# Vector engine rework: group scores of the second router by the eight-way maximum, and new places for the search constants and the layer-1 score-matrix copies

A Trainium2 kernel in raw Bass, reviewed for correctness before it was run.

## The reference

~~~python
import numpy as np
import jax
import jax.numpy as jnp
def _softmax(x, axis=-1):
    return jax.nn.softmax(x, axis=axis)
def _gelu(x):
    return jax.nn.gelu(x, approximate=True)
def _silu(x):
    return jax.nn.silu(x)
def _sigmoid(x):
    return jax.nn.sigmoid(x)
def _layernorm(x, axis=-1, eps=1e-05):
    m = jnp.mean(x, axis=axis, keepdims=True)
    v = jnp.var(x, axis=axis, keepdims=True)
    return (x - m) / jnp.sqrt(v + eps)
def _scatter_add(tgt, idx, src, axis=0):
    return tgt.at[idx].add(src)
def _segment_sum(src, seg, n):
    return jax.ops.segment_sum(src, seg, n)
kernel_name = 'mk_xattn_ffn_d2_seqx_r8_94c3e8'
def setup_inputs(seed: int=0):
    np.random.seed(seed)
    _w = jnp.asarray
    def _rec_inputs():
        import jax
        import jax.numpy as jnp
        _rk = jax.random.key(seed)
        x = 0.0002279 + 0.9999 * jax.random.normal(jax.random.fold_in(_rk, 1), (2, 512, 128), jnp.float32)
        _lenS = 512 - jax.random.randint(jax.random.fold_in(_rk, 7), (2,), 0, max(1, 512 // 4) + 1, jnp.int32)
        _lenS2 = 77 - jax.random.randint(jax.random.fold_in(_rk, 8), (2,), 0, max(1, 77 // 4) + 1, jnp.int32)
        _ctx_1024P = jax.random.normal(jax.random.fold_in(_rk, 11), (2, 16, 128), jnp.float32)
        _ctx_1024c = jax.random.dirichlet(jax.random.fold_in(_rk, 511), 0.3 * jnp.ones((16,), jnp.float32), (2, 77))
        _ctx_1024t = jnp.einsum('bsk,bkd->bsd', _ctx_1024c, _ctx_1024P)
        _ctx_1024t = _ctx_1024t * jax.lax.rsqrt(jnp.mean(jnp.square(_ctx_1024t)) + 1e-12) * 0.953939
        ctx_1024 = -0.000392918 + 0.999932 * (_ctx_1024t + 0.3 * jax.random.normal(jax.random.fold_in(_rk, 611), (2, 77, 128), jnp.float32))
        fside_Bx16_0 = 0.119436 + 0.907674 * jax.random.normal(jax.random.fold_in(_rk, 12), (2, 16), jnp.float32)
        return (x, ctx_1024, fside_Bx16_0)
    x, ctx_1024, fside_Bx16_0 = _rec_inputs()
    def _L0_xattn_setup():
        import jax, jax.numpy as jnp
        import numpy as np
        DIM = 128
        HEADS = 16
        DIM_HEAD = 64
        INNER = HEADS * DIM_HEAD
        EPS = 1e-05
        def layernorm(x, w, b):
            mu = jnp.mean(x, axis=-1, keepdims=True)
            var = jnp.mean(jnp.square(x - mu), axis=-1, keepdims=True)
            return (x - mu) * jax.lax.rsqrt(var + EPS) * w + b
        key = jax.random.key(seed)
        ks = jax.random.split(key, 9)
        b, n1, n2 = (4, 512, 32)
        x = jax.random.normal(ks[0], (b, n1, DIM), dtype=jnp.float32)
        latents = jax.random.normal(ks[1], (b, n2, DIM), dtype=jnp.float32)
        shift = jax.random.normal(ks[2], (b, HEADS), dtype=jnp.float32)
        scale = jax.random.normal(ks[3], (b, HEADS), dtype=jnp.float32)
        s = 1.0 / np.sqrt(DIM)
        Wq = jax.random.normal(ks[4], (DIM, INNER), dtype=jnp.float32) * s
        Wkv = jax.random.normal(ks[5], (DIM, 2 * INNER), dtype=jnp.float32) * s
        Wout = jax.random.normal(ks[6], (INNER, DIM), dtype=jnp.float32) * (1.0 / np.sqrt(INNER))
        ln1_w = jnp.ones((DIM,), jnp.float32)
        ln1_b = jnp.zeros((DIM,), jnp.float32)
        ln2_w = jnp.ones((DIM,), jnp.float32)
        ln2_b = jnp.zeros((DIM,), jnp.float32)
        return {'x': x, 'latents': latents, 'shift': shift, 'scale': scale, 'ln1_w': ln1_w, 'ln1_b': ln1_b, 'ln2_w': ln2_w, 'ln2_b': ln2_b, 'Wq': Wq, 'Wkv': Wkv, 'Wout': Wout}
    _L0_xattn_all = _L0_xattn_setup()
    _L0_xattn_in = {k: v for k, v in _L0_xattn_all.items() if k in ('ln1_w', 'ln1_b', 'ln2_w', 'ln2_b', 'Wq', 'Wkv', 'Wout')}
    del _L0_xattn_all
    def _L0_ffn_setup():
        import jax, jax.numpy as jnp
        import numpy as np
        CAPACITY_FACTOR = 1.0
        key = jax.random.key(seed)
        ks = jax.random.split(key, 5)
        B, S, D, E, F = (2, 256, 128, 8, 512)
        x = jax.random.normal(ks[0], (B, S, D), dtype=jnp.float32)
        Ws = jax.random.normal(ks[1], (D, E), dtype=jnp.float32) * (1.0 / np.sqrt(D))
        bs = jnp.zeros((E,), dtype=jnp.float32)
        W1 = jax.random.normal(ks[2], (E, D, F), dtype=jnp.float32) * (1.0 / np.sqrt(D))
        b1 = jnp.zeros((E, F), dtype=jnp.float32)
        W2 = jax.random.normal(ks[3], (E, F, D), dtype=jnp.float32) * (1.0 / np.sqrt(F))
        b2 = jnp.zeros((E, D), dtype=jnp.float32)
        return {'x': x, 'Ws': Ws, 'bs': bs, 'W1': W1, 'b1': b1, 'W2': W2, 'b2': b2}
    _L0_ffn_all = _L0_ffn_setup()
    _L0_ffn_in = {k: v for k, v in _L0_ffn_all.items() if k in ('Ws', 'bs', 'W1', 'b1', 'W2', 'b2')}
    del _L0_ffn_all
    def _L1_xattn_setup():
        import jax, jax.numpy as jnp
        import numpy as np
        B, SQ, SK, D = (4, 256, 256, 128)
        key = jax.random.key(seed)
        ks = jax.random.split(key, 8)
        s = 1.0 / np.sqrt(D)
        return {'input_seq': jax.random.normal(ks[0], (B, SQ, D), jnp.float32), 'condition_seq': jax.random.normal(ks[1], (B, SK, D), jnp.float32), 'Wq': jax.random.normal(ks[2], (D, D), jnp.float32) * s, 'bq': jnp.zeros((D,), jnp.float32), 'Wk': jax.random.normal(ks[3], (D, D), jnp.float32) * s, 'bk': jnp.zeros((D,), jnp.float32), 'Wv': jax.random.normal(ks[4], (D, D), jnp.float32) * s, 'bv': jnp.zeros((D,), jnp.float32)}
    _L1_xattn_all = _L1_xattn_setup()
    _L1_xattn_in = {k: v for k, v in _L1_xattn_all.items() if k in ('Wq', 'bq', 'Wk', 'bk', 'Wv', 'bv')}
    del _L1_xattn_all
    def _L1_ffn_setup():
        import jax, jax.numpy as jnp
        import numpy as np
        from jax import lax
        B, S, H = (2, 128, 128)
        I = 64
        E = 32
        TOP_K = 4
        N_GROUP = 4
        TOPK_GROUP = 2
        SCALE = 2.5
        N_SHARED = 2
        SH_I = I * N_SHARED
        def _route(tokens, router_weight, router_bias):
            logits = tokens.astype(jnp.float32) @ router_weight.astype(jnp.float32).T
            scores = jax.nn.sigmoid(logits)
            sfc = scores + router_bias[None, :]
            T = tokens.shape[0]
            grp = sfc.reshape(T, N_GROUP, E // N_GROUP)
            group_scores = lax.top_k(grp, 2)[0].sum(-1)
            _, gidx = lax.top_k(group_scores, TOPK_GROUP)
            gmask = jax.nn.one_hot(gidx, N_GROUP, dtype=sfc.dtype).sum(1)
            smask = jnp.broadcast_to(gmask[:, :, None], (T, N_GROUP, E // N_GROUP)).reshape(T, E)
            tmp = jnp.where(smask > 0, sfc, 0.0)
            _, topk_idx = lax.top_k(tmp, TOP_K)
            topk_w = jnp.take_along_axis(scores, topk_idx, axis=1)
            topk_w = topk_w / (topk_w.sum(-1, keepdims=True) + 1e-20)
            topk_w = topk_w * SCALE
            return (topk_idx, topk_w)
        key = jax.random.key(seed)
        ks = jax.random.split(key, 10)
        std = 0.02
        return {'hidden_states': jax.random.normal(ks[0], (B, S, H), jnp.float32), 'router_weight': jax.random.normal(ks[1], (E, H), jnp.float32) * std, 'router_bias': jnp.zeros((E,), jnp.float32), 'gate_w': jax.random.normal(ks[2], (E, I, H), jnp.float32) * std, 'up_w': jax.random.normal(ks[3], (E, I, H), jnp.float32) * std, 'down_w': jax.random.normal(ks[4], (E, H, I), jnp.float32) * std, 'shared_gate_w': jax.random.normal(ks[5], (SH_I, H), jnp.float32) * std, 'shared_up_w': jax.random.normal(ks[6], (SH_I, H), jnp.float32) * std, 'shared_down_w': jax.random.normal(ks[7], (H, SH_I), jnp.float32) * std}
    _L1_ffn_all = _L1_ffn_setup()
    _L1_ffn_in = {k: v for k, v in _L1_ffn_all.items() if k in ('router_weight', 'router_bias', 'gate_w', 'up_w', 'down_w', 'shared_gate_w', 'shared_up_w', 'shared_down_w')}
    del _L1_ffn_all
    return {'x': x, 'ctx_1024': ctx_1024, 'fside_Bx16_0': fside_Bx16_0, 'L0_xattn_ln1_w': _L0_xattn_in['ln1_w'], 'L0_xattn_ln1_b': _L0_xattn_in['ln1_b'], 'L0_xattn_ln2_w': _L0_xattn_in['ln2_w'], 'L0_xattn_ln2_b': _L0_xattn_in['ln2_b'], 'L0_xattn_Wq': _L0_xattn_in['Wq'], 'L0_xattn_Wkv': _L0_xattn_in['Wkv'], 'L0_xattn_Wout': _L0_xattn_in['Wout'], 'L0_ffn_Ws': _L0_ffn_in['Ws'], 'L0_ffn_bs': _L0_ffn_in['bs'], 'L0_ffn_W1': _L0_ffn_in['W1'], 'L0_ffn_b1': _L0_ffn_in['b1'], 'L0_ffn_W2': _L0_ffn_in['W2'], 'L0_ffn_b2': _L0_ffn_in['b2'], 'L1_xattn_Wq': _L1_xattn_in['Wq'], 'L1_xattn_bq': _L1_xattn_in['bq'], 'L1_xattn_Wk': _L1_xattn_in['Wk'], 'L1_xattn_bk': _L1_xattn_in['bk'], 'L1_xattn_Wv': _L1_xattn_in['Wv'], 'L1_xattn_bv': _L1_xattn_in['bv'], 'L1_ffn_router_weight': _L1_ffn_in['router_weight'], 'L1_ffn_router_bias': _L1_ffn_in['router_bias'], 'L1_ffn_gate_w': _L1_ffn_in['gate_w'], 'L1_ffn_up_w': _L1_ffn_in['up_w'], 'L1_ffn_down_w': _L1_ffn_in['down_w'], 'L1_ffn_shared_gate_w': _L1_ffn_in['shared_gate_w'], 'L1_ffn_shared_up_w': _L1_ffn_in['shared_up_w'], 'L1_ffn_shared_down_w': _L1_ffn_in['shared_down_w']}
def reference(x, ctx_1024, fside_Bx16_0, L0_xattn_ln1_w, L0_xattn_ln1_b, L0_xattn_ln2_w, L0_xattn_ln2_b, L0_xattn_Wq, L0_xattn_Wkv, L0_xattn_Wout, L0_ffn_Ws, L0_ffn_bs, L0_ffn_W1, L0_ffn_b1, L0_ffn_W2, L0_ffn_b2, L1_xattn_Wq, L1_xattn_bq, L1_xattn_Wk, L1_xattn_bk, L1_xattn_Wv, L1_xattn_bv, L1_ffn_router_weight, L1_ffn_router_bias, L1_ffn_gate_w, L1_ffn_up_w, L1_ffn_down_w, L1_ffn_shared_gate_w, L1_ffn_shared_up_w, L1_ffn_shared_down_w):
    import jax
    import jax.numpy as jnp
    def _L0_xattn_ref(x, latents, shift, scale, ln1_w, ln1_b, ln2_w, ln2_b, Wq, Wkv, Wout):
        import jax, jax.numpy as jnp
        import numpy as np
        DIM = 128
        HEADS = 16
        DIM_HEAD = 64
        INNER = HEADS * DIM_HEAD
        EPS = 1e-05
        def layernorm(x, w, b):
            mu = jnp.mean(x, axis=-1, keepdims=True)
            var = jnp.mean(jnp.square(x - mu), axis=-1, keepdims=True)
            return (x - mu) * jax.lax.rsqrt(var + EPS) * w + b
        b = x.shape[0]
        xn = layernorm(x, ln1_w, ln1_b)
        ln = layernorm(latents, ln2_w, ln2_b)
        q = ln @ Wq
        kv = xn @ Wkv
        k, v = jnp.split(kv, 2, axis=-1)
        q = q.reshape(b, -1, HEADS, DIM_HEAD)
        k = k.reshape(b, -1, HEADS, DIM_HEAD)
        v = v.reshape(b, -1, HEADS, DIM_HEAD)
        q = q * (1.0 + scale[:, None, :, None]) + shift[:, None, :, None]
        attn_scale = DIM_HEAD ** (-0.5)
        qk = jnp.einsum('bihd,bjhd->bhij', q.astype(jnp.float32), k.astype(jnp.float32)) * attn_scale
        attn = jax.nn.softmax(qk, axis=-1).astype(v.dtype)
        out = jnp.einsum('bhij,bjhd->bihd', attn, v)
        out = out.reshape(b, -1, INNER)
        return out @ Wout
    def _L0_ffn_ref(x, Ws, bs, W1, b1, W2, b2):
        import jax, jax.numpy as jnp
        import numpy as np
        CAPACITY_FACTOR = 1.0
        B, S, D = x.shape
        E = Ws.shape[1]
        N = B * S
        k = int(CAPACITY_FACTOR * N / E)
        xf = x.reshape(N, D)
        route_prob = jax.nn.softmax(xf @ Ws + bs, axis=-1).T
        route_vals, routes = jax.lax.top_k(route_prob, k)
        xin = xf[routes]
        h = jax.nn.gelu(jnp.einsum('ekd,edf->ekf', xin, W1) + b1[:, None, :])
        out = jnp.einsum('ekf,efd->ekd', h, W2) + b2[:, None, :]
        out = out * route_vals[..., None]
        final = jnp.zeros((N, D), dtype=x.dtype).at[routes.reshape(-1)].add(out.reshape(-1, D))
        return final.reshape(B, S, D)
    def _L1_xattn_ref(input_seq, condition_seq, Wq, bq, Wk, bk, Wv, bv):
        import jax, jax.numpy as jnp
        import numpy as np
        B, SQ, SK, D = (4, 256, 256, 128)
        q = jnp.einsum('bsd,ed->bse', input_seq, Wq) + bq
        k = jnp.einsum('btd,ed->bte', condition_seq, Wk) + bk
        v = jnp.einsum('btd,ed->bte', condition_seq, Wv) + bv
        scores = jnp.einsum('bse,bte->bst', q, k)
        attn = jax.nn.softmax(scores, axis=-1)
        attended = jnp.einsum('bst,bte->bse', attn, v)
        return attended
    def _L1_ffn_ref(hidden_states, router_weight, router_bias, gate_w, up_w, down_w, shared_gate_w, shared_up_w, shared_down_w):
        import jax, jax.numpy as jnp
        import numpy as np
        from jax import lax
        B, S, H = (2, 128, 128)
        I = 64
        E = 32
        TOP_K = 4
        N_GROUP = 4
        TOPK_GROUP = 2
        SCALE = 2.5
        N_SHARED = 2
        SH_I = I * N_SHARED
        def _route(tokens, router_weight, router_bias):
            logits = tokens.astype(jnp.float32) @ router_weight.astype(jnp.float32).T
            scores = jax.nn.sigmoid(logits)
            sfc = scores + router_bias[None, :]
            T = tokens.shape[0]
            grp = sfc.reshape(T, N_GROUP, E // N_GROUP)
            group_scores = lax.top_k(grp, 2)[0].sum(-1)
            _, gidx = lax.top_k(group_scores, TOPK_GROUP)
            gmask = jax.nn.one_hot(gidx, N_GROUP, dtype=sfc.dtype).sum(1)
            smask = jnp.broadcast_to(gmask[:, :, None], (T, N_GROUP, E // N_GROUP)).reshape(T, E)
            tmp = jnp.where(smask > 0, sfc, 0.0)
            _, topk_idx = lax.top_k(tmp, TOP_K)
            topk_w = jnp.take_along_axis(scores, topk_idx, axis=1)
            topk_w = topk_w / (topk_w.sum(-1, keepdims=True) + 1e-20)
            topk_w = topk_w * SCALE
            return (topk_idx, topk_w)
        tokens = hidden_states.reshape(-1, H)
        topk_idx, topk_w = _route(tokens, router_weight, router_bias)
        gate_vals = jax.nn.silu(jnp.einsum('th,eih->tei', tokens, gate_w))
        up_vals = jnp.einsum('th,eih->tei', tokens, up_w)
        hidden_vals = gate_vals * up_vals
        expert_out = jnp.einsum('tei,ehi->teh', hidden_vals, down_w)
        sel = jnp.take_along_axis(expert_out, topk_idx[:, :, None], axis=1)
        mixed = (sel * topk_w[:, :, None].astype(sel.dtype)).sum(1)
        mixed = mixed.reshape(hidden_states.shape)
        sg = jax.nn.silu(jnp.einsum('bsh,ih->bsi', hidden_states, shared_gate_w))
        su = jnp.einsum('bsh,ih->bsi', hidden_states, shared_up_w)
        shared = jnp.einsum('bsi,hi->bsh', sg * su, shared_down_w)
        return mixed + shared
    x = x + _L0_xattn_ref(ctx_1024, _layernorm(x, axis=-1), fside_Bx16_0, fside_Bx16_0, L0_xattn_ln1_w, L0_xattn_ln1_b, L0_xattn_ln2_w, L0_xattn_ln2_b, L0_xattn_Wq, L0_xattn_Wkv, L0_xattn_Wout)
    x = x + _L0_ffn_ref(_layernorm(x, axis=-1), L0_ffn_Ws, L0_ffn_bs, L0_ffn_W1, L0_ffn_b1, L0_ffn_W2, L0_ffn_b2)
    x = x + _L1_xattn_ref(_layernorm(x, axis=-1), ctx_1024, L1_xattn_Wq, L1_xattn_bq, L1_xattn_Wk, L1_xattn_bk, L1_xattn_Wv, L1_xattn_bv)
    x = x + _L1_ffn_ref(_layernorm(x, axis=-1), L1_ffn_router_weight, L1_ffn_router_bias, L1_ffn_gate_w, L1_ffn_up_w, L1_ffn_down_w, L1_ffn_shared_gate_w, L1_ffn_shared_up_w, L1_ffn_shared_down_w)
    return x
_drawn_inputs = setup_inputs
def setup_inputs(seed=0):
    import zlib
    import numpy as np
    out = dict(_drawn_inputs(seed))
    spreads = {'L0_xattn_ln1_w': (1.0, 0.2),
     'L0_xattn_ln1_b': (0.0, 0.1),
     'L0_xattn_ln2_w': (1.0, 0.2),
     'L0_xattn_ln2_b': (0.0, 0.1),
     'L0_ffn_bs': (0.0, 0.1),
     'L0_ffn_b1': (0.0, 0.1),
     'L0_ffn_b2': (0.0, 0.1),
     'L1_xattn_bq': (0.0, 0.1),
     'L1_xattn_bk': (0.0, 0.8),
     'L1_xattn_bv': (0.0, 0.1),
     'L1_ffn_router_bias': (0.0, 0.8)}
    factors = {'L1_ffn_router_weight': 8.0,
     'L1_ffn_gate_w': 8.0,
     'L1_ffn_up_w': 8.0,
     'L1_ffn_down_w': 8.0,
     'L1_ffn_shared_gate_w': 8.0,
     'L1_ffn_shared_up_w': 8.0,
     'L1_ffn_shared_down_w': 8.0}
    for name, (base, spread) in spreads.items():
        noise = np.random.default_rng([zlib.crc32(name.encode()), seed]).standard_normal(out[name].shape)
        drawn = base * np.exp(spread * noise) if base else spread * noise
        out[name] = jnp.asarray(drawn.astype(out[name].dtype))
    for name, factor in factors.items():
        out[name] = (out[name] * factor).astype(out[name].dtype)
    return out
~~~

## The kernel before

This version passed the check below.

Parts that the change does not touch are left out, as marked.

~~~python
from contextlib import ExitStack
import concourse.bass as bass
from concourse import mybir
ALU = mybir.AluOpType
ACT = mybir.ActivationFunctionType
X = mybir.AxisListType.X
F32 = mybir.dt.float32
BF16 = mybir.dt.bfloat16
I32 = mybir.dt.int32
F32R = mybir.dt.float32r
P = 128
B = 2
T = 8
TB = T // B
N = T * P
J = 77
BJ = B * J
H, DH = 16, 64
PAIRS = H // 2
JM, JR = 64, J - 64
RG = 8 * JR
NC = PAIRS + 2
HB = [6, 6, 4]
E0, F0 = 8, 512
FC = F0 // P
CAP = N // E0
SEARCH = 10
NM = 7
E1, I1 = 32, 64
NG, GE = 4, 8
CH = E1 * I1 // P
CHS = CH + 1
LEAD = 7
SECOND = 20
BY_DVE = 29
CATCH_UP = 23
NHU, NHW = LEAD + 2, 3
EPS = 1e-5
def block_kernel(nc, x, ctx, ctx_t, cols, f_pair, f_head, row, w_kv, wq_t, w_out, w1, w2, b2, l1w, gate, up, down,
                 out):
    es = ExitStack()
    with es:
        def sb(name, shape, dt=F32):
            return es.enter_context(nc.sbuf_tensor(name, shape, dt))
        def sem(name):
            return es.enter_context(nc.semaphore(name))
        ps = es.enter_context(nc.psum_tensor("ps", [P, 8, 512], F32))
# ... lines 48 to 65 left out
        pair_sel = sb("pair_sel", [2, P])
        digit_i = sb("digit_i", [P, NM], I32)
        digits = sb("digits", [P, SEARCH, NM], I32)
        esel = sb("esel", [3 * E1, CH * P], BF16)
        earlier = sb("earlier", [P, NG, NG])
        scan_keep = sb("scan_keep", [P, TB, E1])
        c_nat = sb("c_nat", [J, B, P])
        cT = sb("cT", [P, BJ])
        cl = sb("cl", [P, 6 + E0 * FC])
        fp = sb("fp", [2, 2 * PAIRS])
# ... lines 76 to 91 left out
        zc = sb("zc", [J, B, P])
        xnT = sb("xnT", [P, BJ])
        scl = sb("scl", [P, PAIRS, B])
        wks = sb("wks", [P, H])
        cr = sb("cr", [H, 3, B, J])
        crp = sb("crp", [H, 3, B, J], BF16)
        crow = sb("crow", [3, H, B, J], BF16)
        mx1 = sb("mx1", [P, 2, H])
        sm1 = sb("sm1", [P, 2, H])
        rc1 = sb("rc1", [P, 2, H])
        pe_ = part_of(0, 2 * H * J, "p (s h j) -> p s h j", s=2, h=H)
        pn = part_of(2 * H * J, 2 * H * J, "p (s k) -> p s k", s=2)
        pT = part_of(4 * H * J, 2 * NC * P, "p (s c q) -> p s c q", s=2, c=NC)
        lg = sb("lg", [P, T, E0])
        pr = sb("pr", [P, T, E0])
        sm8 = sb("sm8", [P, 3, T])
        prr = sb("prr", [P, 2, T, E0])
        prp = sb("prp", [P, T, E0, 3], BF16)
        zr = wqT
        zp = sb("zp", [P, 3, T, P], BF16)
        cand = sb("cand", [P, NM, E0], I32)
        best = sb("best", [P, 2, NM + 1, E0])
        cmp = sb("cmp", [P, NM, T, E0], BF16)
        ge = sb("ge", [P, 2, T, E0], BF16)
        need = sb("need", [P, E0])
        ceq = sb("ceq", [P, T, E0])
        q1 = sb("q1", [P, T, E0])
        q2 = sb("q2", [P, T, E0])
        slot = sb("slot", [P, T, E0])
        S = part_of(0, T * E0 * P // 2, "p (t e s) -> p t e s", BF16, t=T, e=E0)
        ST = part_of(T * E0 * P // 2, T * E0 * P // 2, "p (t e s) -> p t e s", BF16, t=T, e=E0)
        xin = wv[:].rearrange("p (e s) -> p e s", e=E0)
        pv = sb("pv", [P, E0])
        hg = wk[:].rearrange("p (s f q) -> p s f q", s=2, f=FC)
        y1 = sb("y1", [P, P])
        y2 = sb("y2", [P, P])
        y3 = sb("y3", [P, P])
        yp = sb("yp", [P, 2, 3, P], BF16)
        k1T = sb("k1T", [P, BJ])
        c1 = sb("c1", [1, BJ])
        M1 = sb("M1", [P, BJ])
        v1 = sb("v1", [J, B, P])
        p1 = sb("p1", [P, B, TB, J])
        p1T = sb("p1T", [J, B, TB * P])
        sm4 = sb("sm4", [P, B, 3, TB])
        sc = sb("sc", [P, B, TB, E1])
        sf = sb("sf", [P, TB, E1])
        a4 = sb("a4", [P, 2, TB, NG, 4])
        a2 = sb("a2", [P, 4, TB, NG, 2])
        a1 = sb("a1", [P, 4, TB, NG])
        scrap = sb("scrap", [1, 1])
        gg = sb("gg", [P, 2, TB, NG, NG])
        gm = sb("gm", [P, 2, TB, NG])
        top8 = sb("top8", [P, TB, 8])
        r1 = sb("r1", [P, TB, E1])
        r2 = sb("r2", [P, TB, E1])
        r3 = sb("r3", [P, TB, E1])
        n4 = sb("n4", [P, 2, TB])
        wp = sb("wp", [P, TB, 3, E1], BF16)
        wT = sb("wT", [3 * E1, N], BF16)
        W = TB * P
        with ExitStack() as first:
            dn = first.enter_context(nc.sbuf_tensor("dn", [P, CHS * P], F32))
        dn_lo = sb("dn_lo", [P, CHS * P], F32R)
        with ExitStack() as first:
            gs = first.enter_context(nc.sbuf_tensor("gs", [P, CHS * P], F32))
            us = first.enter_context(nc.sbuf_tensor("us", [P, CHS * P], F32))
            vmain = gs[:, 0:PAIRS * B * P].rearrange("p (c b k) -> p c b k", c=PAIRS, b=B)
            vrem = us[:, 0:2 * B * 5 * RG].rearrange("p (q b k) -> p q b k", q=2, b=B)
            M = first.enter_context(nc.sbuf_tensor("M", [P, B, H, J], F32))
            U = first.enter_context(nc.sbuf_tensor("U", [P, B, NC, P], F32))
            kT = first.enter_context(nc.sbuf_tensor("kT", [P, PAIRS, B, J], F32))
            wo = first.enter_context(nc.sbuf_tensor("wo", [P, PAIRS, P], F32))
            M_hi = first.enter_context(nc.sbuf_tensor("M_hi", [P, B, H, J], F32R))
            M_lo = first.enter_context(nc.sbuf_tensor("M_lo", [P, B, H, J], F32R))
            zq_hi = first.enter_context(nc.sbuf_tensor("zq_hi", [P, N], F32R))
            zq_lo = first.enter_context(nc.sbuf_tensor("zq_lo", [P, N], F32R))
        gate_lo = sb("gate_lo", [P, CHS * P], F32R)
        up_lo = sb("up_lo", [P, CHS * P], F32R)
        gate_hi = sb("gate_hi", [P, CHS * P], F32R)
        up_hi = sb("up_hi", [P, CHS * P], F32R)
        z_hi = sb("z_hi", [P, N], F32R)
        z_lo = sb("z_lo", [P, N], F32R)
        with ExitStack() as first:
            w1s = first.enter_context(nc.sbuf_tensor("w1s", [P, E0, F0], F32))
            w2s = first.enter_context(nc.sbuf_tensor("w2s", [P, E0, FC, P], F32))
        dn_hi = sb("dn_hi", [P, CHS * P], F32R)
        hw_hi = sb("hw_hi", [P, 3, W], F32R)
        hw_lo = sb("hw_lo", [P, 3, W], F32R)
        sb("ffn_rest", [P, 2 * E0 * F0 - CHS * P - 6 * W])
        hu = part_of(0, NHU * W, "p (s q) -> p s q", s=NHU)
        hw = part_of(NHU * W, NHW * W, "p (s q) -> p s q", s=NHW)
        sg = part_of((NHU + NHW) * W, 2 * W, "p (s q) -> p s q", s=2)
        yT = region[:, (NHU + NHW + 2) * W:(NHU + NHW + 3) * W]
        UB = [7, 3, 4, 6]
        WARM = [5, 4, 8, 4, 14, 2, 18, 4, 3, 15]
        PIECES = [(0, 0, TB), (1, 0, TB // 2), (1, TB // 2, TB)]
        weigh, chunk = [], 0
        for step in range(B * CHS + 3):
            many = 0 if step < LEAD else 2 if step >= CATCH_UP and step % 2 == 0 else 1
            many = min(many, step - chunk, B * CHS - chunk)
            weigh.append(list(range(chunk, chunk + many)))
            chunk += many
        weigh += [[], []]
        BACK = next(step for step in range(len(weigh)) if CH in weigh[step]) + 2
# ... lines 197 to 206 left out
        consts_ready = sem("consts_ready")
        moe_consts_ready = sem("moe_consts_ready")
        dve_step = sem("dve_step")
        act_step = sem("act_step")
# ... lines 211 to 251 left out
        l1v_ready = sem("l1v_ready")
        l1m_done = sem("l1m_done")
        l1m_ready = sem("l1m_ready")
        lg_done = sem("lg_done")
        lgs_ready = sem("lgs_ready")
# ... lines 257 to 315 left out
        def _(sp):
# ... lines 317 to 321 left out
            sp.dma_start(wo[:], w_out.rearrange("(c p) d -> p c d", p=P)).then_inc(ld["wo"], 16)
            sp.dma_start(rw[:], row.broadcast_to([P, E0 + P + E1])).then_inc(ld["row"], 16)
            sp.wait_ge(crp_ready, 1)
            for part in range(3):
                sp.dma_start(crow[part:part + 1, :, :, :], crp[:, part, :, :]).then_inc(crow_ready, 16)
            sp.dma_start(cT[:], ctx_t).then_inc(ld["ctx_t"], 16)
            sp.dma_start(lw[:], l1w).then_inc(ld["l1w"], 16)
            sp.dma_start(b2s[:].rearrange("p e d -> p (e d)"), b2.broadcast_to([P, E0 * P])).then_inc(ld["b2"], 16)
            sp.wait_ge(u_done, 5)
            sp.dma_start(gs[:], gate).then_inc(ld["gate"], 16)
# ... lines 332 to 343 left out
        def _(pool):
# ... lines 345 to 361 left out
            pool.wait_ge(ctx_stats, 1)
            link(g.tensor_scalar(rstdc[:], mvc[:, :, 1], EPS, None, ALU.add))
            g.tensor_tensor(rstdc[:], rstdc[:], neghalf[0:J, 0:B], ALU.pow).then_inc(ctx_rstd, 1)
            g.memset(vmain, 0.0)
            g.memset(vrem, 0.0).then_inc(vzero, 1)
            def ln(a, b, count):
                pool.wait_ge(ln_stats, count)
                link(g.tensor_scalar(veps[:, a:b], mv[:, a:b, 1], EPS, None, ALU.add))
                return g.tensor_tensor(rstd[:, a:b], veps[:, a:b], neghalf[:, a:b], ALU.pow)
            pool.wait_ge(ks_read, 1)
# ... lines 372 to 381 left out
            g.iota(slot_no[:], [[1, P]], base=1, channel_multiplier=0, allow_small_or_imprecise_dtypes=True)
            g.iota(digit_i[:], [[1, NM]], base=1, channel_multiplier=0)
            link(g.memset(earlier[:], 1.0))
            g.affine_select(out=earlier[:], in_=earlier[:], compare_op=ALU.is_gt, fill=0.0, base=0,
                            pattern=[[1, NG], [-1, NG]], channel_multiplier=0)
            link(g.memset(scan_keep[:], 1.0))
            link(g.memset(scan_keep[:, :, 0:1], 0.0))
            g.memset(esel[0:1, 0:1], 1.0).then_inc(moe_consts_ready, 1)
            pool.wait_ge(pool_step, steps[0])
            def low_parts(b):
# ... lines 392 to 397 left out
            for i in range(T):
# ... lines 399 to 403 left out
                for j0, nj, at in ((0, JM, 0), (JM, JR, H * JM)):
                    ins = g.tensor_tensor(pn[:, s, at:at + H * nj].rearrange("p (h j) -> p h j", h=H),
                                          pe_[:, s, :, j0:j0 + nj],
                                          rc1[:, s].unsqueeze(2).broadcast_to([P, H, nj]), ALU.mult)
                ins.then_inc(nrm_done, 1)
                if i == 1:
# ... lines 410 to 455 left out
        def _(act):
# ... lines 457 to 462 left out
            for k in range(3):
                act.wait_ge(m_done, 2 * k + 1)
                nh = min(3, 8 - 3 * k)
                for b in range(B):
                    src = bank(3 + k, 0, nh * BJ).rearrange("p (h b j) -> p h b j", h=nh, b=B)
                    ins = a.activation(M[:, b, 6 * k:6 * k + 2 * nh:2, :], src[:, :, b, :], ACT.Copy)
                ins.then_inc(m_even, 1)
# ... lines 470 to 483 left out
            for k in range(4):
                act.wait_ge(vrem_ready, k + 1)
                for h2 in range(2):
                    r = slice(DH * h2, DH * h2 + DH)
                    src = ps[r, 3 + k, 0:2 * BJ].rearrange("p (c b j) -> p c b j", c=2, b=B)
                    ins = a.activation(vmain[r, 2 * k:2 * k + 2, :, JM * h2:JM * h2 + JM], src[:, :, :, 0:JM], ACT.Copy)
                ins.then_inc(vmain_ready, 1)
# ... lines 491 to 608 left out
        def _(pe):
            mm = nc.tensor.matmul
            tr = nc.tensor.transpose
            def keep_clock(n, b):
                for _ in range(n):
                    mm(bank(b), ones16[:], ones16[:].unsqueeze(1).broadcast_to([P, 4, P]), start=True, stop=True)
            pe.wait_ge(consts_ready, 1)
            keep_clock(WARM[0], 6)
# ... lines 617 to 624 left out
            for k in range(3):
                for c in range(3 * k, min(3 * k + 3, PAIRS)):
                    ins = mm(bank(k, BJ * (c - 3 * k), BJ), wk[:, P * c:P * c + P], xnT[:], start=True, stop=True)
                ins.then_inc(k_done, 1)
            pe.wait_ge(wks_ready, 1)
            pe.wait_ge(scl_ready, 1)
            mm(bank(7, 0, BJ, H), wks[:], xnT[:], start=True, stop=True).then_inc(ks_done, 1)
            def trans_tiles(t0, t1, b, count):
                pe.wait_ge(z_ready, count)
# ... lines 634 to 639 left out
            for k in range(3):
                pe.wait_ge(kT_ready, k + 1)
                for h2 in range(2):
                    r = slice(DH * h2, DH * h2 + DH)
                    for c in range(3 * k, min(3 * k + 3, PAIRS)):
                        ins = mm(bank(3 + k if h2 == 0 else [6, 0, 1][k], BJ * (c - 3 * k), BJ), wqT[r, c, :],
                                 kT[r, c].rearrange("p b j -> p (b j)"), start=True, stop=True)
                    ins.then_inc(m_done, 1)
            pe.wait_ge(ld["wv"], 16)
            for k in range(4):
# ... lines 650 to 653 left out
                for c in range(2 * k, 2 * k + 2):
                    ins = mm(bank(3 + k, BJ * (c - 2 * k), BJ), wv[:, P * c:P * c + P], xnT[:], start=True, stop=True)
                ins.then_inc(v_done, 1)
            pe.wait_ge(ks_read, 1)
# ... lines 658 to 706 left out
            def turn(i):
# ... lines 708 to 714 left out
                for k in range(3):
                    for c in range(4 * k, min(4 * k + 4, NC)):
                        if c < PAIRS:
                            ins = tr(bank(3 + k, P * (c % 4), P), pn[:, s, P * c:P * c + P], ident[:])
# ... lines 719 to 755 left out
            pe.wait_ge(ld["ctx_t"], 16)
            mm(bank(3, 0, BJ), l1kT, cT[:], start=True, stop=True).then_inc(l1k_done, 1)
            for b in range(B):
                ins = mm(bank(4, P * b, P, J), cT[:, J * b:J * b + J], l1vT, start=True, stop=True)
            ins.then_inc(l1v_done, 1)
            trans_tiles(T - 1, T, 0, 2 * T)
            pe.wait_ge(l1k_ready, 1)
            mm(bank(5, 0, BJ), l1q, k1T[:], start=True, stop=True)
            mm(bank(5, 256, BJ, 1), cl[:, 4:5], k1T[:], start=True, stop=True).then_inc(l1m_done, 1)
            logits(TB, T - 1, 4)
            logits(T - 1, T, 5).then_inc(lg_done, 1)
            keep_clock(WARM[2], 6)
            for k in range(SEARCH):
                pe.wait_ge(cmp_ready, k + 1)
                for t in range(T):
# ... lines 771 to 776 left out
            for k in range(T - 1):
                for w in range(2):
                    mm(rank[:, w, k + 1:T, :], ones16[:],
                       ge[:, w, k, :].unsqueeze(1).broadcast_to([P, T - 1 - k, E0]),
                       start=False, stop=(k == T - 2), skip_group_check=True)
            for t in range(T):
# ... lines 783 to 847 left out
            scatter(E0 - 1)
            pe.wait_ge(l1m_ready, 1)
            pe.wait_ge(l1v_ready, 1)
            pe.wait_ge(pv_sum, 1)
            keep_clock(WARM[6], 7)
            pe.wait_ge(x2_ready, 1)
            for b in range(B):
                mm(bank(2 + 2 * b, 0, TB * J).rearrange("p (t j) -> p t j", t=TB), ones_row[:],
                   c1[:, J * b:J * b + J].unsqueeze(1).broadcast_to([1, TB, J]), start=True, stop=False,
                   skip_group_check=True)
            for b in range(B):
# ... lines 859 to 861 left out
                for t in range(TB):
                    ins = mm(bank(2 + 2 * b, J * t, J), zT[:, P * (TB * b + t):P * (TB * b + t) + P],
                             M1[:, J * b:J * b + J], start=False, stop=(t == TB - 1), skip_group_check=True)
                ins.then_inc(s1_done, 1)
            for b in range(B):
# ... lines 867 to 958 left out
        def _(dve):
# ... lines 960 to 990 left out
            dve.wait_ge(zcT_done, 1)
            v.tensor_scalar(xnT[:], bank(7, 64, BJ), cl[:, 0:1], cl[:, 1:2], ALU.mult, ALU.add).then_inc(xnT_ready, 1)
            dve.wait_ge(ld["wk"], 16)
            v.tensor_reduce(wks[:], wk[:].rearrange("p (h d) -> p h d", h=H), X, ALU.add).then_inc(wks_ready, 1)
# ... lines 995 to 998 left out
            for k in range(3):
                dve.wait_ge(k_done, k + 1)
                c0, c1_ = 3 * k, min(3 * k + 3, PAIRS)
                v.tensor_tensor(kT[:, c0:c1_], bank(k, 0, BJ * (c1_ - c0)).rearrange("p (c b j) -> p c b j", b=B, j=J),
                                scl[:, c0:c1_, :].unsqueeze(3).broadcast_to([P, c1_ - c0, B, J]), ALU.mult)\
                 .then_inc(kT_ready, 1)
            dve.wait_ge(ks_done, 1)
# ... lines 1006 to 1012 left out
            for k in range(3):
                dve.wait_ge(m_done, 2 * k + 2)
                nh = min(3, 8 - 3 * k)
                for b in range(B):
                    src = bank([6, 0, 1][k], 0, nh * BJ).rearrange("p (h b j) -> p h b j", h=nh, b=B)
                    ins = v.tensor_copy(M[:, b, 6 * k + 1:6 * k + 2 * nh:2, :], src[:, :, b, :])
                ins.then_inc(m_odd, 1)
# ... lines 1020 to 1022 left out
            for k in range(4):
                dve.wait_ge(v_done, k + 1)
                for h2 in range(2):
                    r = slice(DH * h2, DH * h2 + DH)
                    src = ps[r, 3 + k, 0:2 * BJ].rearrange("p (c b j) -> p c b j", c=2, b=B)
                    for c in range(2):
                        pp = (2 * k + c) % 4
# ... lines 1030 to 1032 left out
            SG = [(0, 12), (12, 16)]
# ... lines 1034 to 1037 left out
            def submax(i):
                s = i % 2
                for g, (a, b) in enumerate(SG):
                    dve.wait_ge(s_done, 2 * i + g + 1)
                    k = 2 - g
                    link(v.tensor_reduce(mx1[:, s, a:b].rearrange("p (k h) -> p k h", k=k), sbank(g), X, ALU.max))
                    if i >= 2:
                        dve.wait_ge(nrm_done, i - 1)
                    h = (b - a) // k
                    v.tensor_tensor(pe_[:, s, a:b, :].rearrange("p (k h) j -> p k h j", k=k), sbank(g),
                                    mx1[:, s, a:b].rearrange("p (k h) -> p k h", k=k).unsqueeze(3)
                                    .broadcast_to([P, k, h, J]), ALU.subtract).then_inc(sub_done, 1)
            def sums(i):
                s = i % 2
                dve.wait_ge(exp_done, 2 * i + 2)
                link(v.tensor_reduce(sm1[:, s, :], pe_[:, s], X, ALU.add))
                v.reciprocal(rc1[:, s, :], sm1[:, s, :]).then_inc(rc_ready, 1)
            def resid(i):
                dve.wait_ge(pv_done, i + 1)
                v.tensor_tensor(xs[:, i, :], xs[:, i, :], bank(6 + i % 2, 0, P), ALU.add).then_inc(x1_ready, 1)
                if 0 < i < T - 1:
                    dve.wait_ge(x1_ready, i)
                    ins = v.bn_stats(st[:, i - 1, :], xs[:, i - 1, :])
                    if i == TB:
                        link(ins)
            def aggregate(t0, t1):
                for t in range(t0, t1):
                    ins = v.bn_aggr(mv[:, t, :], st[:, t, :])
                ins.then_inc(ln_stats, 1)
            for i in range(T + 3):
                if 1 <= i <= T:
                    sums(i - 1)
                if i < T:
                    submax(i)
                if i == 1:
                    dve.wait_ge(u_done, 5)
                    v.tensor_copy(U[0:RG, :, 8:10, :], bank(5, 0, 512, RG).rearrange("p (b q d) -> p b q d", b=B, q=2))\
                     .then_inc(u_rem, 1)
                if i >= 3:
                    resid(i - 3)
                if i == T + 1:
                    dve.wait_ge(x1_ready, T - 1)
                    link(v.bn_stats(st[:, T - 2, :], xs[:, T - 2, :]))
                    aggregate(TB, T - 1)
                    dve.wait_ge(ln_rstd, 3)
                    dve.wait_ge(ln_stats, 3)
                    norm(TB, T - 1, rstd)
                if i == TB + 3:
                    aggregate(0, TB)
                if i == T:
                    dve.wait_ge(ln_rstd, 2)
                    dve.wait_ge(ln_stats, 2)
                    norm(0, TB, rstd)
            dve.wait_ge(x1_ready, T)
            link(v.bn_stats(st[:, T - 1, :], xs[:, T - 1, :]))
            aggregate(T - 1, T)
            dve.wait_ge(l1k_done, 1)
            v.tensor_scalar(k1T[:], bank(3, 0, BJ), cl[:, 5:6], None, ALU.add).then_inc(l1k_ready, 1)
            dve.wait_ge(l1v_done, 1)
            dve.wait_ge(ld["row"], 16)
            v.tensor_tensor(v1[:], bank(4, 0, 2 * P, J).rearrange("p (b d) -> p b d", b=B),
                            bv_b[0:J].unsqueeze(1).broadcast_to([J, B, P]), ALU.add).then_inc(l1v_ready, 1)
            dve.wait_ge(ln_rstd, 4)
            dve.wait_ge(ln_stats, 4)
            norm(T - 1, T, rstd)
            dve.wait_ge(l1m_done, 1)
            v.tensor_copy(c1[:], bank(5, 256, BJ, 1))
            v.tensor_copy(M1[:], bank(5, 0, BJ)).then_inc(l1m_ready, 1)
            dve.wait_ge(moe_consts_ready, 1)
            for k in range(SEARCH):
                ins = v.tensor_scalar(digits[:, k, :], digit_i[:], 3 * (SEARCH - 1 - k), None, ALU.logical_shift_left)
            link(ins)
            link(v.memset(best[:], 0.0))
            dve.wait_ge(lg_done, 1)
            bt = lambda a: a.unsqueeze(2).broadcast_to([P, T, E0])
            link(v.tensor_tensor(lg[:], bank(2, 0, T * E0).rearrange("p (t e) -> p t e", t=T),
                                 bs_b.unsqueeze(1).broadcast_to([P, T, E0]), ALU.add))
            link(v.tensor_reduce(sm8[:, 0, :], lg[:], X, ALU.max))
            v.tensor_tensor(lg[:], lg[:], bt(sm8[:, 0, :]), ALU.subtract).then_inc(lgs_ready, 1)
            dve.wait_ge(lge_ready, 1)
            link(v.tensor_reduce(sm8[:, 1, :], lg[:], X, ALU.add))
            link(v.reciprocal(sm8[:, 2, :], sm8[:, 1, :]))
            v.tensor_tensor(pr[:], lg[:], bt(sm8[:, 2, :]), ALU.mult).then_inc(pr_ready, 1)
            dve.wait_ge(pr_ready, 1)
            for k in range(SEARCH):
                cur, nxt = best[:, k % 2], best[:, (k + 1) % 2]
                link(v.tensor_tensor(cand[:], cur[:, 0, :].bitcast(I32).unsqueeze(1).broadcast_to([P, NM, E0]),
                                     digits[:, k, :].unsqueeze(2).broadcast_to([P, NM, E0]), ALU.bitwise_or))
                v.tensor_tensor(cmp[:], pr[:].unsqueeze(1).broadcast_to([P, NM, T, E0]),
                                cand[:].bitcast(F32).unsqueeze(2).broadcast_to([P, NM, T, E0]), ALU.is_ge)\
                 .then_inc(cmp_ready, 1)
                dve.wait_ge(cnt_done, k + 1)
                link(v.scalar_tensor_tensor(out=cur[:, 1:NM + 1, :],
                                            in0=bank(7, 0, NM * E0).rearrange("p (m e) -> p m e", m=NM),
                                            scalar=float(CAP), in1=cand[:].bitcast(F32), op0=ALU.is_ge, op1=ALU.mult))
                link(v.tensor_reduce(nxt[:, 0, :], cur.rearrange("p m e -> p e m"), X, ALU.max))
            thr = best[:, SEARCH % 2, 0, :].unsqueeze(1).broadcast_to([P, T, E0])
            v.tensor_tensor(ge[:, 0], pr[:], thr, ALU.is_gt)
            v.tensor_tensor(ge[:, 1], pr[:], thr, ALU.is_equal).then_inc(ge_ready, 1)
            dve.wait_ge(rank_done, 1)
            dve.wait_ge(ge_ready, 1)
            rank = bank(6, 0, 2 * T * E0).rearrange("p (g t e) -> p g t e", g=2, t=T)
            link(v.tensor_scalar(need[:], bank(7, 64, E0), -1.0, float(CAP), ALU.mult, ALU.add))
            nb = need[:].unsqueeze(1).broadcast_to([P, T, E0])
            v.tensor_tensor(q1[:], rank[:, 1], nb, ALU.is_le)
            link(v.tensor_tensor(ceq[:], rank[:, 1], nb, ALU.min))
            v.tensor_tensor(q2[:], q1[:], ge[:, 1], ALU.mult)
            link(v.tensor_tensor(ceq[:], rank[:, 0], ceq[:], ALU.add))
            link(v.tensor_tensor(q2[:], q2[:], ge[:, 0], ALU.add))
            link(v.tensor_tensor(slot[:], q2[:], ceq[:], ALU.mult))
            for t in range(T):
                for e in range(E0):
                    ins = v.tensor_scalar(S[:, t, e, :], slot_no[:], slot[:, t, e:e + 1], None, ALU.is_equal)
                ins.then_inc(S_ready, 1)
            dve.wait_ge(gather_done, 1)
            v.tensor_reduce(pv[:], bank(2, 0, 3 * E0).rearrange("p (e a) -> p e a", a=3), X, ALU.add)\
             .then_inc(pv_sum, 1)
            dve.wait_ge(pv_sum, 1)
            dve.wait_ge(ld["b2"], 16)
            for e in range(E0):
                s = e % 2
                dve.wait_ge(y_done, e + 1)
                link(v.tensor_tensor(y1[:], bank(7 * (e % 2), 128, P), b2s[:, e, :], ALU.add))
                link(v.tensor_scalar(y2[:], y1[:], pv[:, e:e + 1], None, ALU.mult))
                if e >= 2:
                    dve.wait_ge(sc_done, 2 * (e - 1))
                link(v.tensor_copy(yp[:, s, 0], y2[:]))
                link(v.tensor_tensor(y3[:], y2[:], yp[:, s, 0], ALU.subtract))
                link(v.tensor_copy(yp[:, s, 1], y3[:]))
                v.tensor_tensor(yp[:, s, 2], y3[:], yp[:, s, 1], ALU.subtract).then_inc(yp_ready, 1)
            for b in range(B):
                dve.wait_ge(sc_done, 2 * (E0 - 1) + b + 1)
                link(v.tensor_tensor(xs[:, TB * b:TB * b + TB, :], xs[:, TB * b:TB * b + TB, :],
                                     bank(3 + b).rearrange("p (t d) -> p t d", t=TB), ALU.add))
                stats(TB * b, TB * b + TB).then_inc(ln_stats, 1)
            v.memset(sm4[:], 0.0).then_inc(x2_ready, 1)
            for b in range(B):
                dve.wait_ge(ln_rstd, 5 + b)
                norm(TB * b, TB * b + TB, rstd)
            dve.wait_ge(x2_ready, 1)
            for b in range(B):
                dve.wait_ge(s1_done, b + 1)
                s1 = bank(2 + 2 * b, 0, TB * J).rearrange("p (t j) -> p t j", t=TB)
                link(v.tensor_reduce(sm4[:, b, 0, :], s1, X, ALU.max))
                v.tensor_tensor(p1[:, b], s1, sm4[:, b, 0, :].unsqueeze(2).broadcast_to([P, TB, J]), ALU.subtract)\
                 .then_inc(p1s_ready, 1)
            for b in range(B):
                dve.wait_ge(p1_ready, b + 1)
                link(v.tensor_reduce(sm4[:, b, 1, :], p1[:, b], X, ALU.add))
                link(v.reciprocal(sm4[:, b, 2, :], sm4[:, b, 1, :]))
                dve.wait_ge(pv1_done, b + 1)
                for t in range(TB):
                    q = TB * b + t
                    ins = v.scalar_tensor_tensor(out=xs[:, q, :], in0=bank(5 + 2 * b, P * t, P),
                                                 scalar=sm4[:, b, 2, t:t + 1], in1=xs[:, q, :], op0=ALU.mult,
                                                 op1=ALU.add)
                ins.then_inc(x3_ready, 1)
                dve.wait_ge(x3_ready, b + 1)
                stats(TB * b, TB * b + TB).then_inc(ln_stats, 1)
            for b in range(B):
                dve.wait_ge(ln_rstd, 7 + b)
                norm(TB * b, TB * b + TB, rstd)
            by_group = sf[:].rearrange("p t (g k) -> p (t g) k", g=NG)
            def route_groups(b):
                dve.wait_ge(sig_ready, b + 1)
                link(v.tensor_tensor(sf[:], sc[:, b], rb_b.unsqueeze(1).broadcast_to([P, TB, E1]), ALU.add))
                hi4 = a4[:, 0].rearrange("p t g k -> p (t g) k")
                lo4 = a4[:, 1].rearrange("p t g k -> p (t g) k")
                v.tensor_tensor(hi4, by_group[:, :, 0:4], by_group[:, :, 4:8], ALU.max)
                link(v.tensor_tensor(lo4, by_group[:, :, 0:4], by_group[:, :, 4:8], ALU.min))
                two = [a2[:, k].rearrange("p t g k -> p (t g) k") for k in range(4)]
                v.tensor_tensor(two[0], hi4[:, :, 0:2], hi4[:, :, 2:4], ALU.max)
                v.tensor_tensor(two[1], hi4[:, :, 0:2], hi4[:, :, 2:4], ALU.min)
                link(v.tensor_tensor(two[2], lo4[:, :, 0:2], lo4[:, :, 2:4], ALU.max))
                link(v.tensor_tensor(two[1], two[1], two[2], ALU.max))
                one = [a1[:, k].rearrange("p t g -> p (t g)").unsqueeze(2) for k in range(4)]
                v.tensor_tensor(one[0], two[0][:, :, 0:1], two[0][:, :, 1:2], ALU.max)
                v.tensor_tensor(one[1], two[0][:, :, 0:1], two[0][:, :, 1:2], ALU.min)
                link(v.tensor_tensor(one[2], two[1][:, :, 0:1], two[1][:, :, 1:2], ALU.max))
                link(v.tensor_tensor(one[1], one[1], one[2], ALU.max))
                link(v.tensor_tensor(one[0], one[0], one[1], ALU.add))
            def route_mask(b):
                mine = a1[:, 0].unsqueeze(3).broadcast_to([P, TB, NG, NG])
                other = a1[:, 0].unsqueeze(2).broadcast_to([P, TB, NG, NG])
                v.tensor_tensor(gg[:, 0], other, mine, ALU.is_gt)
                link(v.tensor_tensor(gg[:, 1], other, mine, ALU.is_equal))
                link(v.tensor_tensor(gg[:, 1], gg[:, 1], earlier[:].unsqueeze(1).broadcast_to([P, TB, NG, NG]),
                                     ALU.mult))
                link(v.tensor_tensor(gg[:, 0], gg[:, 0], gg[:, 1], ALU.add))
                link(v.tensor_reduce(gm[:, 0], gg[:, 0], X, ALU.add))
                link(v.tensor_scalar(gm[:, 1], gm[:, 0], 2.0, None, ALU.is_lt))
                link(v.tensor_tensor(by_group, by_group, gm[:, 1].rearrange("p t g -> p (t g)").unsqueeze(2)
                                     .broadcast_to([P, TB * NG, GE]), ALU.mult))
            def route_top(b):
                for t in range(TB):
                    ins = v.max(top8[:, t, :], sf[:, t, :])
                link(ins)
                fourth = top8[:, :, 3:4].broadcast_to([P, TB, E1])
                v.tensor_tensor(r1[:], sf[:], fourth, ALU.is_gt)
                link(v.tensor_tensor(r2[:], sf[:], fourth, ALU.is_equal))
                v.tensor_reduce(n4[:, 0, :], r1[:], X, ALU.add)
                link(v.tensor_tensor_scan(r3[:].rearrange("p t e -> p (t e)"),
                                          scan_keep[:].rearrange("p t e -> p (t e)"),
                                          r2[:].rearrange("p t e -> p (t e)"), 0.0, ALU.mult, ALU.add))
                link(v.tensor_tensor(r3[:], r3[:], n4[:, 0, :].unsqueeze(2).broadcast_to([P, TB, E1]), ALU.add))
                link(v.scalar_tensor_tensor(out=r3[:], in0=r3[:], scalar=4.0, in1=r2[:], op0=ALU.is_le, op1=ALU.mult))
                link(v.tensor_tensor(r3[:], r3[:], r1[:], ALU.add))
            def route_weights(b):
                link(v.tensor_tensor(r3[:], r3[:], sc[:, b], ALU.mult))
                link(v.tensor_reduce(n4[:, 0, :], r3[:], X, ALU.add))
                link(v.tensor_scalar(n4[:, 0, :], n4[:, 0, :], 1e-20, None, ALU.add))
                link(v.reciprocal(n4[:, 1, :], n4[:, 0, :]))
                link(v.scalar_tensor_tensor(out=r3[:], in0=r3[:], scalar=2.5,
                                            in1=n4[:, 1, :].unsqueeze(2).broadcast_to([P, TB, E1]),
                                            op0=ALU.mult, op1=ALU.mult))
                if b == 1:
                    dve.wait_ge(wt_done, 1)
                link(v.tensor_copy(wp[:, :, 0, :], r3[:]))
                link(v.tensor_tensor(r1[:], r3[:], wp[:, :, 0, :], ALU.subtract))
                link(v.tensor_copy(wp[:, :, 1, :], r1[:]))
                v.tensor_tensor(wp[:, :, 2, :], r1[:], wp[:, :, 1, :], ALU.subtract).then_inc(wp_ready, 1)
            def mul_up(n):
                dve.wait_ge(sg_ready, n + 1)
                dve.wait_ge(u1_done, n + 1)
                if n >= NHU and (n - NHU) % CHS == CH:
                    wait_lo(dve, n - NHU)
                v.tensor_tensor(hu[:, n % NHU, :], sg[:, n % 2, :], bank(2 + n % 2), ALU.mult).then_inc(hu_ready, 1)
            def mul_w(n):
                b, c = divmod(n, CHS)
# ... lines 1267 to 1289 left out
            ROUTE = [route_groups, route_mask, route_top, route_weights]
# ... lines 1291 to 1314 left out
def kernel(**inputs):
# ... lines 1316 to 1321 left out
    per = {
        "x": g["x"].reshape(T, P, P).transpose(1, 0, 2),
        "ctx": g["ctx_1024"],
        "ctx_t": g["ctx_1024"].reshape(BJ, P).T,
        "cols": np.concatenate([col(g[k]) for k in ("L0_xattn_ln1_w", "L0_xattn_ln1_b", "L0_xattn_ln2_w",
                                                    "L0_xattn_ln2_b", "L1_xattn_bq", "L1_xattn_bk",
# ... lines 1328 to 1341 left out
        "down": np.concatenate([g["L1_ffn_down_w"].transpose(0, 2, 1).reshape(CH, P, P),
                                g["L1_ffn_shared_down_w"].T[None]]).transpose(1, 0, 2).reshape(P, -1),
    }
    nc = bacc.Bacc("TRN2", target_bir_lowering=False, num_devices=1)
    arrays, args = {}, []
    for name, a in per.items():
        a = np.ascontiguousarray(a)
        arrays[f"in_{name}_dram"] = a
        args.append(nc.dram_tensor(f"in_{name}_dram", a.shape, mb.dt.from_np(a.dtype), kind="ExternalInput").ap())
    args.append(nc.dram_tensor("out_0_dram", (B, TB * P, P), F32, kind="ExternalOutput").ap())
# ... lines 1352 to 1355 left out
~~~

## The change

The change shortens the Vector engine's critical path. Each expert group has exactly eight members, so one `v.max` per token tile and group sorts it, and the group score is the sum of the first two results; this replaces a ladder of pairwise max and min and saves SBUF. The digit table and the zeroing of `best` move into the attention loop, at `i == T + 1`, where the engine has slack. The copies of `c1` and `M1` out of PSUM move into the first two search rounds, where the engine would otherwise wait for the Tensor engine's counts.

~~~diff
--- before.py
+++ after.py
@@ -135,11 +135,10 @@
         p1T = sb("p1T", [J, B, TB * P])
         sm4 = sb("sm4", [P, B, 3, TB])
         sc = sb("sc", [P, B, TB, E1])
         sf = sb("sf", [P, TB, E1])
-        a4 = sb("a4", [P, 2, TB, NG, 4])
-        a2 = sb("a2", [P, 4, TB, NG, 2])
-        a1 = sb("a1", [P, 4, TB, NG])
+        best8 = sb("best8", [P, TB, NG, GE])
+        sum2 = sb("sum2", [P, TB, NG])
         scrap = sb("scrap", [1, 1])
         gg = sb("gg", [P, 2, TB, NG, NG])
         gm = sb("gm", [P, 2, TB, NG])
         top8 = sb("top8", [P, TB, 8])
@@ -1081,8 +1080,14 @@
                     aggregate(TB, T - 1)
                     dve.wait_ge(ln_rstd, 3)
                     dve.wait_ge(ln_stats, 3)
                     norm(TB, T - 1, rstd)
+                    dve.wait_ge(moe_consts_ready, 1)
+                    for k in range(SEARCH):
+                        ins = v.tensor_scalar(digits[:, k, :], digit_i[:], 3 * (SEARCH - 1 - k), None,
+                                              ALU.logical_shift_left)
+                    link(ins)
+                    link(v.memset(best[:], 0.0))
                 if i == TB + 3:
                     aggregate(0, TB)
                 if i == T:
                     dve.wait_ge(ln_rstd, 2)
@@ -1099,16 +1104,8 @@
                             bv_b[0:J].unsqueeze(1).broadcast_to([J, B, P]), ALU.add).then_inc(l1v_ready, 1)
             dve.wait_ge(ln_rstd, 4)
             dve.wait_ge(ln_stats, 4)
             norm(T - 1, T, rstd)
-            dve.wait_ge(l1m_done, 1)
-            v.tensor_copy(c1[:], bank(5, 256, BJ, 1))
-            v.tensor_copy(M1[:], bank(5, 0, BJ)).then_inc(l1m_ready, 1)
-            dve.wait_ge(moe_consts_ready, 1)
-            for k in range(SEARCH):
-                ins = v.tensor_scalar(digits[:, k, :], digit_i[:], 3 * (SEARCH - 1 - k), None, ALU.logical_shift_left)
-            link(ins)
-            link(v.memset(best[:], 0.0))
             dve.wait_ge(lg_done, 1)
             bt = lambda a: a.unsqueeze(2).broadcast_to([P, T, E0])
             link(v.tensor_tensor(lg[:], bank(2, 0, T * E0).rearrange("p (t e) -> p t e", t=T),
                                  bs_b.unsqueeze(1).broadcast_to([P, T, E0]), ALU.add))
@@ -1125,8 +1122,13 @@
                                      digits[:, k, :].unsqueeze(2).broadcast_to([P, NM, E0]), ALU.bitwise_or))
                 v.tensor_tensor(cmp[:], pr[:].unsqueeze(1).broadcast_to([P, NM, T, E0]),
                                 cand[:].bitcast(F32).unsqueeze(2).broadcast_to([P, NM, T, E0]), ALU.is_ge)\
                  .then_inc(cmp_ready, 1)
+                if k == 0:
+                    dve.wait_ge(l1m_done, 1)
+                    v.tensor_copy(c1[:], bank(5, 256, BJ, 1))
+                if k == 1:
+                    v.tensor_copy(M1[:], bank(5, 0, BJ)).then_inc(l1m_ready, 1)
                 dve.wait_ge(cnt_done, k + 1)
                 link(v.scalar_tensor_tensor(out=cur[:, 1:NM + 1, :],
                                             in0=bank(7, 0, NM * E0).rearrange("p (m e) -> p m e", m=NM),
                                             scalar=float(CAP), in1=cand[:].bitcast(F32), op0=ALU.is_ge, op1=ALU.mult))
@@ -1200,26 +1202,16 @@
             by_group = sf[:].rearrange("p t (g k) -> p (t g) k", g=NG)
             def route_groups(b):
                 dve.wait_ge(sig_ready, b + 1)
                 link(v.tensor_tensor(sf[:], sc[:, b], rb_b.unsqueeze(1).broadcast_to([P, TB, E1]), ALU.add))
-                hi4 = a4[:, 0].rearrange("p t g k -> p (t g) k")
-                lo4 = a4[:, 1].rearrange("p t g k -> p (t g) k")
-                v.tensor_tensor(hi4, by_group[:, :, 0:4], by_group[:, :, 4:8], ALU.max)
-                link(v.tensor_tensor(lo4, by_group[:, :, 0:4], by_group[:, :, 4:8], ALU.min))
-                two = [a2[:, k].rearrange("p t g k -> p (t g) k") for k in range(4)]
-                v.tensor_tensor(two[0], hi4[:, :, 0:2], hi4[:, :, 2:4], ALU.max)
-                v.tensor_tensor(two[1], hi4[:, :, 0:2], hi4[:, :, 2:4], ALU.min)
-                link(v.tensor_tensor(two[2], lo4[:, :, 0:2], lo4[:, :, 2:4], ALU.max))
-                link(v.tensor_tensor(two[1], two[1], two[2], ALU.max))
-                one = [a1[:, k].rearrange("p t g -> p (t g)").unsqueeze(2) for k in range(4)]
-                v.tensor_tensor(one[0], two[0][:, :, 0:1], two[0][:, :, 1:2], ALU.max)
-                v.tensor_tensor(one[1], two[0][:, :, 0:1], two[0][:, :, 1:2], ALU.min)
-                link(v.tensor_tensor(one[2], two[1][:, :, 0:1], two[1][:, :, 1:2], ALU.max))
-                link(v.tensor_tensor(one[1], one[1], one[2], ALU.max))
-                link(v.tensor_tensor(one[0], one[0], one[1], ALU.add))
+                for t in range(TB):
+                    for k in range(NG):
+                        ins = v.max(best8[:, t, k, :], sf[:, t, GE * k:GE * k + GE])
+                link(ins)
+                link(v.tensor_tensor(sum2[:].unsqueeze(3), best8[:, :, :, 0:1], best8[:, :, :, 1:2], ALU.add))
             def route_mask(b):
-                mine = a1[:, 0].unsqueeze(3).broadcast_to([P, TB, NG, NG])
-                other = a1[:, 0].unsqueeze(2).broadcast_to([P, TB, NG, NG])
+                mine = sum2[:].unsqueeze(3).broadcast_to([P, TB, NG, NG])
+                other = sum2[:].unsqueeze(2).broadcast_to([P, TB, NG, NG])
                 v.tensor_tensor(gg[:, 0], other, mine, ALU.is_gt)
                 link(v.tensor_tensor(gg[:, 1], other, mine, ALU.is_equal))
                 link(v.tensor_tensor(gg[:, 1], gg[:, 1], earlier[:].unsqueeze(1).broadcast_to([P, TB, NG, NG]),
                                      ALU.mult))
~~~

## The check

The check is the build for the chip, then a run in the instruction-level simulator with its race detector on. The run must end, and the outputs must be finite and agree with the reference within bounds. The ways it can end:

A. it passes
B. a data race: two accesses to the same memory (SBUF, PSUM or DRAM) that nothing orders, a PSUM bank conflict among them
C. a semaphore race: a wait that different increments can meet, or an increment or clear that is not ordered with a wait and can change what the wait sees
D. deadlock or hang: instructions wait on each other for ever, whether the build finds the cycle, the simulator stops, or the run times out
E. NaN or inf turns up in an output or on the way
F. wrong values: finite, but they differ from the reference by more than the check allows
G. a read of memory that was never written or still holds another tile's data, or an access out of bounds
H. the build refuses the kernel: no space, an operand or instruction that the hardware rules do not allow, or a check of the builder such as low-precision accumulation
I. the chip stops the program with an error

## The review, before the run

**PSUM bank 5, the riskiest move.** PE writes `mm(bank(5, 0, BJ), l1q, k1T[:]...)` and `mm(bank(5, 256, BJ, 1)...)`, the second with `.then_inc(l1m_done, 1)`. DVE now reads the bank later: `c1` in round 0 after `dve.wait_ge(l1m_done, 1)`, `M1` in round 1.
- The single increment covers both matmuls, because PE completes them in order. The wait in round 0 also covers the read in round 1.
- The bank must stay untouched until round 1. After the two matmuls PE runs the logits, which DVE reads from bank 2, then `keep_clock(WARM[2], 6)`. The counts are read from `bank(7, 0, NM * E0)`.
- PE cannot pass the search before `cmp_ready` reaches 10. The third increment already comes from a DVE instruction behind the `M1` copy, so later users of bank 5 are ordered behind both reads.
- What is not visible is the body of PE's search loop. A clock-keeping matmul there aimed at bank 5 would destroy `M1`. The visible one just before uses bank 6, which is free until `rank`. This place deserves the least trust.

**`l1m_ready`.** It is still incremented once, by the `M1` copy. The `c1` copy is earlier on the same engine, in the pattern the old code used. The visible PE wait comes after `scatter(E0 - 1)`, long after the search. PE needs no `l1m_ready` to reach `lg_done` or to count round 0, so the move closes no cycle.

**The wait inside the search.** In round 0 `cmp_ready` is posted before DVE waits for `l1m_done`. PE issued that matmul before `lg_done`, which DVE has already passed, so the wait is already satisfied.

**`digits` and `best`.** Pool posts `moe_consts_ready` before its `for i in range(T)` loop. At `i == T + 1` DVE has already consumed Pool's normalisations, so the wait cannot block. Both tensors come from plain `sb` calls, not from the overlaid `first` blocks, and nothing between writes them. `link(ins)` and `link(v.memset(best[:], 0.0))` still order them before round 0. The inner `k` does not disturb `i`, and `submax` has its own `k`.

**Group scores.**
- `sf` is linked before the 16 `v.max` calls. Each reads `sf[:, t, GE * k:GE * k + GE]`, eight values, and writes its own eight of `best8`. The existing `top8` call uses the same form with 32 inputs. Eight inputs suffice for eight outputs.
- `link(ins)` on the last call covers all 16 through in-order completion, and the sum is linked before `route_mask`.
- Duplicates must be kept for ties. The existing `fourth` logic already depends on that.
- The value is largest plus second largest, the same two fp32 numbers as before, so `is_gt` and `is_equal` see the same scores.
- `sum2[:].unsqueeze(3)` and both `best8` slices are `[P, TB, NG, 1]`. `mine` and `other` have the same shapes as with `a1[:, 0]`.
- The in-place mask on `by_group` comes after linked reads of `sf`. The second batch rewrites `best8` and `sum2` many links after their last reads.

**Space and leftovers.** The removed tensors take 128 + 128 + 64 = 320 floats per partition; the new ones take 128 + 16 = 144. Both are multiples of 32 bytes, so later tensors keep their alignment. No visible line still names `a4`, `a2` or `a1`.

**Uninitialised data.** Columns 0 and 1 of every `best8` group are written before the sum. `c1` and `M1` are written before their only visible reader.

Chances: A 0.88, B 0.04, C 0.01, D 0.01, E 0.005, F 0.03, G 0.005, H 0.015, I 0.005.

Forecast: A

## The result

The version passed the check.

## Which parts matter

Each of these was run through the same check:

- the change without its part at lines 1085 to 1085 (from `if i == TB + 3:`) of the kernel before: read memory that it had not written, or went out of bounds ("RuntimeError: Attempt to read data for sbuf tensor best (id: 58) accessed memory that's uninitialized")
- the change without its part at lines 1103 to 1110 (from `dve.wait_ge(l1m_done, 1)`) of the kernel before: passed the check
- the change without its part at lines 1129 to 1129 (from `dve.wait_ge(cnt_done, k + 1)`) of the kernel before: deadlocked ("DeadlockException: Deadlock detected! / simulate(): machine quiescent with 32 timeline(s) still parked — deadlock: /   core 0 I-1909: parked on SemWait { wait: SyncWait { sync_type: semaphore, id: 166, ant_name: Some("l1m_ready"), wait_mode: sem_ge_imm, wait_value: Some(1), wait_reg: None }, receive_overhead_ns: 12 }")

## Why

**The version passes because each moved instruction still runs after its producer and before its first reader, and the new group score uses the same two numbers as the old one.**

**Search constants.** `digits` and `best` are now written at `i == T + 1` of the attention loop.
- Their first reader is the `cand` instruction of search round 0, later on the same engine, with `link(ins)` and `link(v.memset(best[:], 0.0))` in between.
- The part-out run shows that nothing else initialises `best` in time. Without it the simulator reports that "sbuf tensor best (id: 58) accessed memory that's uninitialized".
- The wait on `moe_consts_ready` is safe at the new place. Pool posts it before its `for i in range(T)` loop, and DVE has already waited on `nrm_done` from that loop.

**Copies out of bank 5.** DVE posts `cmp_ready` for round 0, then waits for `l1m_done` and copies `c1`. It copies `M1` after the compare of round 1.
- PE posts `l1m_done` in code order before `lg_done`, which DVE has already passed. So the new wait does not hold up the round-0 count.
- Bank 5 must keep its contents until round 1. Counts are read from bank 7, and the visible `keep_clock(WARM[2], 6)` aims at bank 6. The body of PE's search loop is left out; the pass shows that it neither damages the copied data beyond the check's bounds nor races with the copies.
- Any later PE work behind all ten counts is also behind the `M1` copy, because the third `cmp_ready` increment follows that copy on DVE.

**The increment on `M1`.** With the inserted copies left out, nothing increments `l1m_ready`. The visible waiter is `pe.wait_ge(l1m_ready, 1)`, after `scatter(E0 - 1)` and before the layer-1 score matmuls. The tool reports a timeline parked on a wait for `l1m_ready` to reach 1. This is a missing increment, not a cycle. By the code, DVE cannot get past `dve.wait_ge(s1_done, b + 1)`, since PE posts `s1_done` only after the parked wait.

**The deleted lines.** Keeping the old block as well still passed. In that run `c1`, `M1`, `digits` and `best` are written twice with the same data, and `l1m_ready` reaches 2. The first increment alone would be enough for PE's wait, yet no race was reported. That fits the other orderings: before reading `c1` and `M1`, PE also waits for `pv_sum` and `x2_ready`, which DVE posts long after both copies. The deletion is therefore not needed to pass this check.

**Group scores.** TB × NG gives 16 `v.max` calls, each over eight scores and into its own eight places of `best8`. The old ladder ended in largest plus second largest. The new sum adds columns 0 and 1 of the sorted result, so ties and comparisons see the same scores. `link(ins)` on the last call and the link on the sum order the chain into `route_mask`. Reading columns 1 and 2 would give a different group score, and dropping the link on the sum would leave the read in `route_mask` unordered unless the left-out schedule orders it (neither was run).

**What the evidence does not settle.** No run isolates the `v.max` rewrite. Nothing shows a time, so any gain is unmeasured: after the bias add, 11 ladder instructions became 17 with fewer links. Moving the `M1` copy behind the `s1_done` wait should close a real cycle, because PE waits for `l1m_ready` before the matmuls that post `s1_done` (not run).

## On a chip

The Trainium skill's PSUM page says that two engines on one bank and quadrant at the same moment raise an error, so the DVE reads of bank 5 during PE's counts depend on the left-out search body keeping off that bank; the simulator's race detector found no conflict there. Its VectorE page reports that a Vector instruction can read stale data that the instruction just before it wrote, when no semaphore stands between them, so the `v.max` chain rests on `link` ordering them on the chip as well. No chip run or timing is shown.

## The review in hindsight

The forecast was right. The deciding step was following bank 5 from `l1m_done` to the `M1` copy and noting that the third `cmp_ready` increment comes from behind that copy, together with placing PE's `l1m_ready` wait after `scatter(E0 - 1)`. The run that kept the old copies as well does not test this step; it shows that a second increment did no harm.

The review also said that `l1m_ready` "is still incremented once, by the `M1` copy", and the part-out run confirms that no other increment stands in for it. It named PE's search body, which is left out, as the least trusted place; only the result could close that. It did not mention the waits on `pv_sum` and `x2_ready`, which also put PE's reads of `c1` and `M1` after both copies. That is an extra argument, not an error.

## What to carry to other kernels

When initialisation or a copy moves to another point, treat the insertion and the deletion separately. The inserted block must be the writer, and carry the increment, that later readers wait for: here its absence gave an uninitialised read in one place and a deadlock in the other, while a duplicate block passed, with other waits keeping PE's reads behind both copies. When a PSUM read is delayed, list what every other engine does with that bank in the meantime and find the semaphore that holds back the next writer of that bank.
